# A change to a kernel

A Trainium2 kernel in Tile. Each change is traced through the code before it is run; then its result is given, and at the end why.

## The inputs

From the reference program:

~~~python
kernel_name = 'mk_seq_preln_d2_jaxref_r4_2d83eb'
~~~

The reference program's inputs, by name, type and shape:

~~~text
L0_attn_x: float32 [2, 1024, 512]
L0_attn_Wq: float32 [16, 512, 32]
L0_attn_bq: float32 [16, 32]
L0_attn_Wk: float32 [16, 512, 32]
L0_attn_bk: float32 [16, 32]
L0_attn_Wv: float32 [16, 512, 32]
L0_attn_bv: float32 [16, 32]
L0_attn_Wo: float32 [512, 512]
L0_attn_bo: float32 [512]
L0_ffn_gate_w: float32 [32, 512]
L0_ffn_w_gate_proj: float32 [32, 192, 512]
L0_ffn_w_up_proj: float32 [32, 192, 512]
L0_ffn_w_down_proj: float32 [32, 512, 192]
L1_attn_w_in: float32 [2048, 512]
L1_attn_w_param: float32 [2064, 512]
L1_attn_w_out: float32 [512, 1024]
L1_ffn_lut: float32 [16]
L1_ffn_gate_idx: int32 [1376, 512]
L1_ffn_up_idx: int32 [1376, 512]
L1_ffn_down_idx: int32 [512, 1376]
~~~

## The kernel

This version passes the check below. Parts that the changes do not touch are left out, as marked.

~~~python
from contextlib import ExitStack
from itertools import chain, islice
import concourse.bass as bass
import concourse.tile as tile
from concourse import mybir
from concourse._compat import with_exitstack
F32 = mybir.dt.float32
I32 = mybir.dt.int32
U32 = mybir.dt.uint32
BF16 = mybir.dt.bfloat16
AF = mybir.ActivationFunctionType
ALU = mybir.AluOpType
AX = mybir.AxisListType
PSUM = bass.MemoryType.PSUM
DRAM = bass.MemoryType.DRAM
P = 128
B, T, D = 2, 1024, 512
NT = B * T
NBLK = NT // P
NCC = D // P
LN_EPS = 1e-5
F32_MIN = -3.4028234663852886e38
H, DH = 16, 32
NG = H // 4
TBLK = T // P
E, I, TOPK = 32, 192, 8
NPAIR = E // 2
NHC = 2 * I // P
TT = 512
NTT = NT // TT
CAPB = 5
LASTB = 96
CAP = (CAPB - 1) * P + LASTB
FRONTB = 2
BACK = CAP - FRONTB * P
ROW = D + 1 + E
SH, SD, CT = 16, 64, 8
NHP = SH // 2
NCH = 8
ST = 128
NST = T // ST
NSEQ = ST // 64
SCH = ST // CT
FI, NLUT = 1376, 16
NFC = (FI + P - 1) // P
FTAIL = FI - (NFC - 1) * P
def _moments(nc, g, x_sb, blk, mv):
    stats = g["small"].tile([P, 6], F32, tag="ln_st", name="ln_st")
    nc.vector.bn_stats(stats, x_sb[:, blk, :])
    nc.vector.bn_aggr(mv, stats)
def _norms(nc, g, x_sb, blocks):
    n = len(blocks)
    mv = g["small"].tile([P, n, 2], F32, tag="ln_mv", name="ln_mv")
    for i, blk in enumerate(blocks):
        _moments(nc, g, x_sb, blk, mv[:, i, :])
    rstd = g["small"].tile([P, n], F32, tag="ln_rs", name="ln_rs")
    nc.scalar.activation(rstd, mv[:, :, 1], AF.Sqrt, bias=g["eps"])
    return mv, rstd
def _normed(nc, x_sb, i, blk, norms, pool, row):
    mv, rstd = norms
    xn = pool.tile([P, row[1]], F32, tag=row[0], name="ln_xn")[:, :D]
    nc.vector.tensor_scalar(
        xn, x_sb[:, blk, :], mv[:, i, 0:1], rstd[:, i : i + 1], ALU.subtract, ALU.mult
    )
    return xn
def _turn(nc, g, xn, blk, xnT, psum, tag):
    pt = psum.tile([P, NCC, P], F32, tag=tag, name="ln_pt")
    for cc in range(NCC):
        nc.tensor.transpose(pt[:, cc, :], xn[:, cc * P : (cc + 1) * P], g["ident"])
    nc.scalar.copy(xnT[:, :, blk * P : (blk + 1) * P], pt)
def _layer_norm(nc, g, x_sb, blocks, xnT, pool, psum, tag):
    norms = _norms(nc, g, x_sb, blocks)
    nc.vector.reciprocal(norms[1], norms[1])
    for i, blk in enumerate(blocks):
        xn = _normed(nc, x_sb, i, blk, norms, pool, ("ln_xn", D))
        _turn(nc, g, xn, blk, xnT, psum, tag)
class _Router:
    def __init__(self, tc, g, x_sb, a, pool, rows, acc, kept, left, ready):
        nc = tc.nc
        self.tc, self.g, self.x_sb, self.kept = tc, g, x_sb, kept
# ... lines 81 to 83 left out
        self.over = pool.tile([P, 1], I32, tag="over", name="over")
        self.wr = pool.tile([P, NCC, E], F32, tag="wr", name="wr")
        nc.scalar.dma_start(out=self.wr, in_=a["wr"])
        self.ones = pool.tile([P, P], F32, tag="ones", name="ones")
        nc.gpsimd.memset(self.ones, 1.0)
        self.before = pool.tile([P, P], F32, tag="before", name="before")
# ... lines 90 to 93 left out
        self.number = pool.tile([P, NBLK], I32, tag="number", name="number")
        nc.gpsimd.iota(self.number, pattern=[[P, NBLK]], base=0, channel_multiplier=1)
        self.spare = pool.tile([P, NBLK, TOPK], I32, tag="spare", name="spare")
# ... lines 97 to 100 left out
        self.first = pool.tile([P, E], I32, tag="first", name="first")
        nc.gpsimd.iota(self.first, pattern=[[CAP, E]], base=1, channel_multiplier=0)
        self.last = pool.tile([P, E], I32, tag="last", name="last")
        nc.gpsimd.iota(self.last, pattern=[[CAP, E]], base=CAP, channel_multiplier=0)
        self.room = pool.tile([P, E], F32, tag="room", name="room")
    def count(self, more):
        s = self.pool.tile([P, E], F32, tag="earlier", name="earlier", bufs=3)
        if self.earlier is None:
            self.tc.nc.vector.tensor_copy(s, more)
        else:
            self.tc.nc.vector.tensor_tensor(s, self.earlier, more, ALU.add)
        self.earlier = s
    def total(self, bank):
        total = bank("p", [P, E])
        self.tc.nc.tensor.matmul(total, lhsT=self.ones, rhs=self.earlier, start=True, stop=True)
        return total
    def second(self, bank):
        nc = self.tc.nc
        nc.vector.tensor_scalar(
            self.room, self.total(bank), -1.0, float(CAP), ALU.mult, ALU.add
        )
        nc.vector.tensor_scalar(self.room, self.room, float(BACK), None, ALU.min)
        self.earlier = None
    def route(self, blocks, wk, row_of, bank, apart=False):
        tc, g, x_sb = self.tc, self.g, self.x_sb
# ... lines 126 to 129 left out
        mv = g["small"].tile([P, n, 2], F32, tag="ln_mv", name="ln_mv")
        for i, blk in enumerate(blocks):
# ... lines 132 to 134 left out
        for to in (self.acc[0], self.kept):
            nc.sync.dma_start(
                out=to[b0 * P : (b0 + n) * P, :].rearrange("(n p) d -> p n d", p=P),
                in_=x_sb[:, b0 : b0 + n, :],
            )
        rstd = g["small"].tile([P, n], F32, tag="ln_rs", name="ln_rs")
        nc.scalar.activation(rstd, mv[:, :, 1], AF.Sqrt, bias=g["eps"])
        yield
        nc.vector.reciprocal(rstd, rstd)
        xr = []
        logits = wk.tile([P, n, E], F32, tag="logits", name="logits")
        for i, blk in enumerate(blocks):
            row = row_of(blk)
            xr.append(row)
            nc.vector.tensor_scalar(
                row[:, :D], x_sb[:, blk, :], mv[:, i, 0:1], rstd[:, i : i + 1],
# ... lines 151 to 155 left out
        for row in xr:
# ... lines 157 to 159 left out
            xT.append(wk.tile([P, NCC, P], F32, tag="rt_xT", name="rt_xT", bufs=n))
# ... lines 161 to 170 left out
        top = wk.tile([P, n, TOPK], F32, tag="top", name="top")
        left = wk.tile([P, n, E], F32, tag="left", name="left")
# ... lines 173 to 178 left out
        chosen = wk.tile([P, n, E], F32, tag="chosen", name="chosen")
# ... lines 180 to 192 left out
        valid = wk.tile([P, n, E], F32, tag="valid", name="valid")
        key = wk.tile([P, n, E], F32, tag="key", name="key")
        def each(t):
            return t.unsqueeze(1).to_broadcast([P, n, E])
# ... lines 197 to 204 left out
        slot = wk.tile([P, n, TOPK], F32, tag="slot", name="slot")
        for i in range(n):
            nc.vector.max(slot[:, i, :], key[:, i, :])
        idx = self.pool.tile([P, n, TOPK], U32, tag="idx", name="idx", bufs=3)
        none = wk.tile([P, n, TOPK], F32, tag="none", name="none")
# ... lines 210 to 213 left out
        ex = wk.tile([P, n, E], F32, tag="ex", name="ex")
# ... lines 215 to 220 left out
        den = wk.tile([P, n], F32, tag="den", name="den")
# ... lines 222 to 229 left out
        miss = wk.tile([P, n, E], F32, tag="miss", name="miss")
# ... lines 231 to 235 left out
        return blocks, xr, idx
    def send(self, routed, places, after=None):
        tc = self.tc
        blocks, xr, idx = routed
# ... lines 240 to 257 left out
    def finish(self, bank):
        nc = self.tc.nc
        more = self.pool.tile([P, E], F32, tag="more", name="more")
        nc.vector.tensor_tensor(more, self.total(bank), self.room, ALU.subtract)
        most = self.pool.tile([P, 1], F32, tag="most", name="most")
        nc.vector.tensor_reduce(most, more, AX.X, ALU.max)
        nc.vector.tensor_scalar(self.over, most, 0.0, None, ALU.is_gt)
def _after(tc, later, earlier, kind=mybir.DependencyClass.Sync):
    tc.add_manual_dep(
        later.ins, earlier.ins.name, mybir.DependencyInfo(kind, mybir.DependencyReason.DATA)
    )
def _attention(tc, g, x_sb, a, router, gates, load_gates, make_experts):
    nc = tc.nc
    rows, acc, ready = router.rows, router.acc, router.ready
    with ExitStack() as ctx:
        wp = ctx.enter_context(tc.tile_pool(name="at_w", bufs=1, side="right"))
        ps_f = ctx.enter_context(tc.tile_pool(name="at_ps_f", bufs=2, space=PSUM))
        dr = ctx.enter_context(tc.tile_pool(name="at_dr", bufs=2, space=DRAM))
        inner = ctx.enter_context(ExitStack())
        kv = inner.enter_context(tc.tile_pool(name="at_kv", bufs=1))
        wk = inner.enter_context(tc.tile_pool(name="at_wk", bufs=2))
        pp = inner.enter_context(tc.tile_pool(name="at_p", bufs=1))
        rp = inner.enter_context(tc.tile_pool(name="at_row", bufs=4))
        ps_s = inner.enter_context(tc.tile_pool(name="at_ps_s", bufs=4, space=PSUM))
        ps_y = inner.enter_context(tc.tile_pool(name="at_ps_y", bufs=2, space=PSUM))
        def load_x(blocks):
            for blk in blocks:
                nc.sync.dma_start(
                    out=x_sb[:, blk, :], in_=a["x"][blk * P : (blk + 1) * P, :]
                )
        w = {}
        def load_w(n, tag):
            w[n] = wp.tile([P, NCC, D], F32, tag=tag, name=n)
            nc.sync.dma_start(out=w[n], in_=a[n])
        def load_qk(n):
            w[n] = (
                gates.tile([P, NCC, 2 * I], F32, tag="wgu", name=n, bufs=2),
                wp.tile([P, NCC, P], F32, tag=n, name=n),
            )
            for t, c in zip(w[n], (0, 2 * I)):
                nc.sync.dma_start(out=t, in_=a[n][:, :, c : c + t.shape[2]])
        load_x(range(TBLK // 2))
        load_qk("wq")
        load_qk("wk")
        load_x(range(TBLK // 2, TBLK))
        load_w("wv", "wvo")
        load_x(range(TBLK, NBLK))
        cmask = wp.tile([P, P], F32, tag="cmask", name="cmask")
        nc.scalar.dma_start(out=cmask, in_=a["consts"][:, 3, :])
        bqk = wp.tile([P, 2, NG], F32, tag="bqk", name="bqk")
        nc.scalar.dma_start(out=bqk, in_=a["bqk"])
        bqs = wp.tile([P, NG], F32, tag="bqs", name="bqs")
        bvo = wp.tile([P, 2, D], F32, tag="bvo", name="bvo")
        for i in range(2):
            nc.scalar.dma_start(out=bvo[:, i, :], in_=a["bvo"][i].partition_broadcast(P))
        blank = rp.tile([P, ROW], F32, tag="row", name="blank")
        nc.gpsimd.memset(blank, 0.0)
        nob = wp.tile([P, 1], I32, tag="nob", name="nob")
        nc.gpsimd.iota(nob, pattern=[[0, 1]], base=NT, channel_multiplier=1)
        nc.gpsimd.tensor_copy(blank[:, D : D + 1], nob)
        def clear():
            for n in range(E * CAPB):
                yield rows[1 + n * P : 1 + (n + 1) * P, :], blank
            for n in range(NBLK + 1):
                yield acc[1][n * P : (n + 1) * P, :], blank[:, :D]
            yield acc[0][NT : NT + P, :], blank[:, :D]
        clearing = clear()
        def clear_some(n, after):
            for dst, src in islice(clearing, n):
                t = nc.sync.dma_start(out=dst, in_=src)
                _after(tc, t, after)
                if src is blank:
                    ready.append(t)
        qa = [kv.tile([P, 2, T], F32, tag=f"qa{i}", name=f"qa{i}") for i in range(2)]
        ka = [kv.tile([P, 2, T], F32, tag=f"ka{i}", name=f"ka{i}") for i in range(2)]
        nm = kv.tile([P, 4, P], F32, tag="nm", name="nm")
        xnT = kv.tile([P, NCC, T], F32, tag="xnT", name="xnT")
        v = kv.tile([P, TBLK, H // 2, 3, DH], F32, tag="v", name="v")
        nc.gpsimd.memset(v[:, :, :, 1, :], 1.0)
        nc.gpsimd.memset(nm, 0.0)
        for i in range(2):
            for r in (DH, 3 * DH):
                nc.gpsimd.tensor_copy(
                    ka[i][r : r + DH],
                    g["ident"][r : r + DH, r : r + 2].unsqueeze(2).to_broadcast([DH, 2, T]),
                )
        def normalise(b):
            for grp in range(TBLK // 4):
                blocks = range(b * TBLK + grp * 4, b * TBLK + grp * 4 + 4)
                norms = _norms(nc, g, x_sb, blocks)
                yield
                nc.vector.reciprocal(norms[1], norms[1])
                before = None
                for i, blk in enumerate(blocks):
                    xn = _normed(nc, x_sb, i, blk, norms, rp, ("row", ROW))
                    if before:
                        _turn(nc, g, *before, xnT, ps_f, "f")
                    before = xn, blk % TBLK
                    yield
                _turn(nc, g, *before, xnT, ps_f, "f")
                yield
        def output_bias(b):
            for blk in range(b * TBLK, (b + 1) * TBLK):
                tc.keep_in_program_order(
                    nc.gpsimd.tensor_tensor(
                        x_sb[:, blk, :], x_sb[:, blk, :], bvo[:, 1, :], ALU.add
                    )
                )
                yield
        def project_v(b):
            for sb in range(TBLK):
                pv = ps_f.tile([P, D], F32, tag="f", name="pv")
                for cc in range(NCC):
                    nc.tensor.matmul(
                        pv,
                        lhsT=xnT[:, cc, sb * P : (sb + 1) * P],
                        rhs=w["wv"][:, cc, :],
                        start=cc == 0,
                        stop=cc == NCC - 1,
                    )
                nc.vector.tensor_tensor(
                    v[:, sb, :, 0:3:2, :],
                    pv.rearrange("p (h k d) -> p h k d", k=2, d=DH),
                    bvo[:, 0, :].rearrange("p (h k d) -> p h k d", k=2, d=DH),
                    ALU.add,
                )
                yield
        def project_qk(i):
            b, gi = divmod(i, NG)
            q, k = qa[i % 2], ka[i % 2]
            for r in (DH, 3 * DH):
                nc.gpsimd.memset(q[r : r + DH], 0.0)
            for hf in range(2):
                tok = slice(hf * 512, (hf + 1) * 512)
                for s, (dst, wn) in enumerate(((q, "wq"), (k, "wk"))):
                    pq = ps_f.tile([P, 512], F32, tag="f", name="pq")
                    for cc in range(NCC):
                        nc.tensor.matmul(
                            pq,
                            lhsT=w[wn][gi // 3][:, cc, gi % 3 * P : (gi % 3 + 1) * P],
                            rhs=xnT[:, cc, hf * 512 : (hf + 1) * 512],
                            start=cc == 0,
                            stop=cc == NCC - 1,
                        )
                    for j in range(4):
                        r, to = j * DH, (j % 2) * 2 * DH
                        o = dst[to : to + DH, j // 2, tok]
                        scale = (DH**-0.5, 1.0)[s]
                        if j % 2:
                            bias = (bqs, bqk[:, 1])[s][r : r + DH, gi : gi + 1]
                            nc.scalar.activation(
                                o, pq[r : r + DH], AF.Identity, bias=bias, scale=scale
                            )
                        else:
                            bias = bqk[r : r + DH, s, gi : gi + 1]
                            nc.vector.tensor_scalar(
                                o, pq[r : r + DH], bias, scale, ALU.add, ALU.mult
                            )
                    yield
        mxs = {}
# ... lines 418 to 432 left out
        def maxima(i, psum, tag):
            q, k = qa[i % 2], ka[i % 2]
            mx = mxs[i] = g["small"].tile(
                [P, TBLK, 2, 2, 4], F32, tag="mx", name="mx", bufs=2
            )
            nc.gpsimd.memset(mx, F32_MIN)
            piece = {}
            for unit in units:
                sp = [psum.tile([P, 512], F32, tag=tag, name="sp") for _ in range(2)]
                at = []
                c0 = 0
                for tb, pr, k0, k1 in unit:
                    c1 = c0 + (k1 - k0) * P
                    at.append((c0, c1))
                    for hh in range(2):
                        half = slice(hh * 64, hh * 64 + 64)
                        nc.tensor.matmul(
                            sp[hh][:, c0:c1],
                            lhsT=q[half, pr, tb * P : (tb + 1) * P],
                            rhs=k[half, pr, k0 * P : k1 * P],
                            start=True,
                            stop=True,
                        )
                    c0 = c1
                for hh in range(2):
                    for (tb, pr, k0, k1), (c0, c1) in zip(unit, at):
                        m = mx[:, tb, pr, hh]
                        if k1 == tb + 1:
                            c1 -= P
                            junk = wk.tile([P, P], F32, tag="junk", name="junk", bufs=1)
                            nc.vector.tensor_tensor_reduce(
                                out=junk, in0=sp[hh][:, c1 : c1 + P], in1=cmask,
                                scale=1.0, scalar=F32_MIN, op0=ALU.add, op1=ALU.max,
                                accum_out=m[:, 3:4],
                            )
                        if c1 > c0:
                            n = piece[tb, pr, hh] = piece.get((tb, pr, hh), -1) + 1
                            nc.vector.tensor_reduce(
                                m[:, n : n + 1], sp[hh][:, c0:c1], AX.X, ALU.max
                            )
                yield
        def fold(i, hf):
# ... lines 475 to 482 left out
            pt = ps_s.tile([P, 4, P], F32, tag="s", name="nm_ps")
# ... lines 484 to 492 left out
        turn = [0]
        division = iter(())
        def finish(i, qt, y):
            gi = i % NG
            sums = dr.tile([4, 512], F32, tag="sums", name="sums")
            inv = dr.tile([4, 512], F32, tag="inv", name="inv")
            raw = wk.tile([P, 2, 512], F32, tag="raw", name="raw", bufs=1)
# ... lines 500 to 504 left out
            sm = g["small"].tile([P, 16], F32, tag="sm", name="sm", bufs=2)
# ... lines 506 to 509 left out
            rb = wk.tile([P, 2, 512], F32, tag="rb", name="rb", bufs=1)
# ... lines 511 to 522 left out
        def scores(i, qt, kb):
# ... lines 524 to 526 left out
            for j in range(4):
                half = slice((j % 2) * 64, (j % 2) * 64 + 64)
                st = ps_s.tile([P, 512], F32, tag="s", name="st")
# ... lines 530 to 538 left out
                if n < TBLK:
                    pT = router.pool.tile([P, ROW], F32, tag=f"row{n}", name="pT")[:, :512]
                else:
                    pT = pp.tile([P, 512], F32, tag=f"p{n}", name="pT")
# ... lines 543 to 569 left out
        def project_out(b, y):
            for tb in range(TBLK):
                po = ps_f.tile([P, D], F32, tag="f", name="po")
                for cc in range(NCC):
                    nc.tensor.matmul(
                        po, lhsT=y[:, cc, tb * P : (tb + 1) * P], rhs=w["wo"][:, cc, :],
                        start=cc == 0, stop=cc == NCC - 1,
                    )
                blk = b * TBLK + tb
                nc.vector.tensor_tensor(x_sb[:, blk, :], x_sb[:, blk, :], po, ALU.add)
                yield
        def run(steps):
            for _ in steps:
                pass
        def route_first():
            ready, sent = [], []
            def bank(tag, shape):
                return ps_f.tile(shape, F32, tag="f", name="rt_" + tag)
            def row_of(blk):
                return rp.tile([P, ROW], F32, tag="row", name="row")
            def routing():
                for blk in range(0, TBLK, 2):
                    while blk > 2 * len(sent) + 2:
                        yield
                    routed = yield from router.route([blk, blk + 1], wk, row_of, bank)
                    ready.append(router.send(routed, range(TOPK)))
                    yield
            def sending():
                for _ in range(TBLK // 2):
                    while not ready:
                        yield
                    yield from ready.pop(0)
                    sent.append(True)
            return routing(), sending()
        def route_last(y):
            experts = make_experts()
            psum = ctx.enter_context(tc.tile_pool(name="rt_ps", bufs=1, space=PSUM))
            router.mask = None
            experts.banks = {"g": (psum, "g", 3), "t": (psum, "t", 2), "o": (ps_f, "f", 2)}
            def bank(tag, shape):
                if tag == "t":
                    return psum.tile(shape, F32, tag="t", name="rt_t", bufs=2)
                return psum.tile(shape, F32, tag="p", name="rt_" + tag)
            def row_of(blk):
                return router.pool.tile(
                    [P, ROW], F32, tag=f"row{blk % TBLK}", name="row"
                )
# ... lines 617 to 620 left out
            for i, blocks in enumerate(parts):
                sk = ctx.enter_context(tc.tile_pool(name=f"rt_wk{i}", bufs=1))
                routes.append(router.route(blocks, sk, row_of, bank, apart=True))
            routed = {}
            def go(r, n=1):
                for _ in range(n):
                    done = advance(routes[r])
                    if done:
                        routed[r] = done[0]
                        run(router.send(routed[r], range(places[r])))
# ... lines 631 to 649 left out
        def advance(routing):
            try:
                next(routing)
            except StopIteration as end:
                return [end.value] if end.value else []
            return []
        def first_groups():
            run(normalise(0))
            nc.vector.tensor_scalar(bqs, bqk[:, 0, :], DH**-0.5, None, ALU.mult)
            run(project_qk(0))
            other = chain(project_v(0), project_qk(1))
            for u, _ in enumerate(maxima(0, ps_s, "s")):
                if u % 3:
                    next(other)
            run(fold(0, 0))
            run(fold(0, 1))
            load_w("wo", "wvo")
        def group(i, beside, sending):
            b, gi = divmod(i, NG)
            if gi == 0:
                yT[0] = wp.tile([P, NG, T], F32, tag="yT", name="yT")
# ... lines 671 to 675 left out
            def one(n):
                nonlocal y
                qt, kb = blocks[n]
                if kb == 0:
                    y = [ps_y.tile([P, 512], F32, tag="y", name="y") for _ in range(2)]
                values(i, qt, kb, made[n], y)
# ... lines 682 to 754 left out
def _look_up(tc, g, a, pool, lut, ffn_w):
# ... lines 756 to 766 left out
    def load(n, width, src, dst):
        idx = pool.tile([P, half], I32, tag="idx", name="idx", bufs=2)[:n, :width]
        nc.sync.dma_start(out=idx, in_=src)
        return idx
    def shorten(idx, n, width, src, dst):
        short = pool.tile([P, half], BF16, tag="short", name="short", bufs=2)[:n, :width]
        nc.scalar.copy(short, idx)
        return short
# ... lines 775 to 777 left out
    for i, (n, width, src, dst) in enumerate(pieces):
        more = pieces[i + 1 : i + 2]
        acc = pool.tile([P, half], F32, tag="acc", name="acc", bufs=2)[:n, :width]
        for k in range(NLUT):
# ... lines 782 to 785 left out
            else:
                hit = pool.tile([P, half], BF16, tag="hit", name="hit", bufs=2)[:n, :width]
# ... lines 788 to 800 left out
def _expert_gates(tc, a, loaded):
    nc = tc.nc
    HB = P // 2
    def load(e, pool, bufs):
        wgu = pool.tile([P, NCC, 2 * I], F32, tag="wgu", name="wgu", bufs=bufs)
# ... lines 806 to 818 left out
class _Experts:
# ... lines 820 to 829 left out
        self.xg, self.wds, self.turned, self.made = {}, {}, {}, {}
        self.turn = 0
        self.both = False
    def bank(self, kind, shape, name):
        pool, tag, bufs = self.banks[kind]
        return pool.tile(shape, F32, tag=tag, name=name, bufs=bufs)
    def expert(self, p):
        return E - 1 - self.order[p][0]
    def of_block(self, p, j):
        return LASTB if j == CAPB - FRONTB - 1 else P
    def columns(self, p):
        return self.blocks(p) * P - self.order[p][1] * (P - LASTB)
    def blocks(self, p):
        return (FRONTB, CAPB - FRONTB)[self.order[p][1]]
    def load_rows(self, p):
# ... lines 845 to 848 left out
        xg = self.wk.tile([P, CAPB - FRONTB, ROW], F32, tag="xg", name="xg", bufs=3)[:, :n]
        needed = [
            s for sent in self.router.sent[: 1 + back] for s in chain(*sent[: E - e])
        ]
# ... lines 853 to 871 left out
    def load_weights(self, n):
# ... lines 873 to 877 left out
        HB = P // 2
        nc = self.tc.nc
        wd = self.wds[n] = self.dw.tile([P, 2, D], F32, tag="wd", name="wd", bufs=4)
# ... lines 881 to 885 left out
    def begin_turn(self, p):
# ... lines 887 to 890 left out
        xgT = self.wk.tile([P, NCC, most * P], F32, tag="xgT", name="xgT", bufs=2)
        tok = self.wk.tile([P, most], U32, tag="tok", name="tok", bufs=4)[:, :n]
        rw = self.wk.tile([P, most], F32, tag="rw", name="rw", bufs=4)[:, :n]
# ... lines 894 to 898 left out
        self.turned[p] = xgT, tok, rw
    def turn_block(self, p, j):
        if p >= len(self.order) or j >= self.blocks(p):
            return
        nc, xg, xgT = self.tc.nc, self.xg[p], self.turned[p][0]
        pt = self.bank("t", [P, NCC, P], "xg_ps")
        m = self.of_block(p, j)
        for cc in range(NCC):
            nc.tensor.transpose(
                pt[:, cc, :m], xg[:m, j, cc * P : (cc + 1) * P], self.g["ident"][:m, :m]
            )
        nc.scalar.copy(xgT[:, :, j * P : j * P + m], pt[:, :, :m])
    def gates(self, p, m):
        nc = self.tc.nc
        HB = P // 2
        cols = self.columns(p)
        xgT, wgu = self.turned[p][0], self.loaded[self.expert(p)]
# ... lines 916 to 922 left out
        if m == 0:
            hT = self.wk.tile([P, most], F32, tag="hT", name="hT", bufs=2)
            hU = self.wk.tile([P, FRONTB * P], F32, tag="hU", name="hU", bufs=2)
            s = self.wk.tile([P, most], F32, tag="s", name="s", bufs=3)
# ... lines 927 to 931 left out
        else:
            hU = self.made[p][1]
            s = self.wk.tile([P, most], F32, tag="s", name="s", bufs=3)
# ... lines 935 to 939 left out
    def down(self, p):
# ... lines 941 to 943 left out
        HB, HD = P // 2, D // 2
        n = self.blocks(p)
        hT, hU, _ = self.made[p]
        wd, (_, tok, rw) = self.wds[self.order[p][0]], self.turned[p]
# ... lines 948 to 957 left out
        for j, o, cols, _ in pieces:
# ... lines 959 to 969 left out
        for j, o in sums:
            y = self.wk.tile([P, D], F32, tag="y", name="y", bufs=6)
# ... lines 972 to 1022 left out
    def rest(self, sends, fetch):
        tc, a = self.tc, self.a
        nc = tc.nc
        with ExitStack() as ctx:
            def pool(name, bufs, space=None):
                kw = {} if space is None else {"space": space}
                return ctx.enter_context(
                    tc.tile_pool(name=name, bufs=bufs, reuse_waits="tile", **kw)
                )
# ... lines 1032 to 1039 left out
            def send(k):
                for routed, places in sends:
                    if places == [k]:
                        for _ in self.router.send(routed, places, self.first):
                            pass
# ... lines 1045 to 1065 left out
def _left_over(tc, g, kept, a, left, acc):
    nc = tc.nc
    with ExitStack() as ctx:
        wp = ctx.enter_context(tc.tile_pool(name="ex_w", bufs=1))
        wk = ctx.enter_context(tc.tile_pool(name="ex_wk", bufs=1))
        ps_g = ctx.enter_context(tc.tile_pool(name="ex_ps_g", bufs=3, space=PSUM))
        ps_u = ctx.enter_context(tc.tile_pool(name="ex_ps_u", bufs=3, space=PSUM))
        ps_o = ctx.enter_context(tc.tile_pool(name="ex_ps_o", bufs=2, space=PSUM))
        dr = ctx.enter_context(tc.tile_pool(name="ex_dr", bufs=1, space=DRAM))
        wT = dr.tile([E, NT], F32, tag="wT", name="wT")
        for grp in range(NBLK // 4):
            lw = wk.tile([P, 4, E], F32, tag="lw", name="lw")
# ... lines 1078 to 1081 left out
            pt = ps_o.tile([P, P], F32, tag="o", name="wt_ps")
            nc.tensor.transpose(pt, lw.rearrange("p b e -> p (b e)"), g["ident"])
            wt = wk.tile([P, P], F32, tag="wt", name="wt")
# ... lines 1085 to 1088 left out
        for tt in range(NTT):
            blocks = range(TT // P)
            tok = slice(tt * TT, (tt + 1) * TT)
            x = wk.tile([P, TT // P, D], F32, tag="x", name="x")
            nc.sync.dma_start(out=x, in_=kept[tok, :].rearrange("(n p) d -> p n d", p=P))
            sums = wk.tile([P, TT // P, D], F32, tag="sums", name="sums")
            nc.sync.dma_start(out=sums, in_=acc[tok, :].rearrange("(n p) d -> p n d", p=P))
            xnT = wk.tile([P, NCC, TT], F32, tag="xnT", name="xnT")
# ... lines 1097 to 1101 left out
            for pair in range(NPAIR):
                w = {}
                for n, m in (("wg", 2 * I), ("wu", 2 * I), ("wd", D)):
                    w[n] = wp.tile([P, NCC if n != "wd" else NHC, m], F32, tag=n, name=n)
                    nc.sync.dma_start(out=w[n], in_=a[n][pair])
                rw = wk.tile([P, NHC, TT], F32, tag="rw", name="rw")
# ... lines 1108 to 1112 left out
                hT = wk.tile([P, NHC, TT], F32, tag="hT", name="hT")
                for c in range(NHC):
                    pg = ps_g.tile([P, TT], F32, tag="g", name="pg")
                    pu = ps_u.tile([P, TT], F32, tag="u", name="pu")
# ... lines 1117 to 1125 left out
                    s = wk.tile([P, TT], F32, tag="s", name="s", bufs=2)
# ... lines 1127 to 1129 left out
                for j, blk in enumerate(blocks):
                    po = ps_o.tile([P, D], F32, tag="o", name="po")
# ... lines 1132 to 1138 left out
def _state_space(tc, g, a, w, acc, x3, then, big, last):
    nc = tc.nc
    HB = P // 2
    NROW = B * SCH
    with ExitStack() as ctx:
        def pool(name, bufs, space=None):
            kw = {} if space is None else {"space": space}
            return ctx.enter_context(
                tc.tile_pool(name=name, bufs=bufs, reuse_waits="tile", **kw)
            )
# ... lines 1149 to 1151 left out
        ps_f = pool("ss_ps_f", 2, PSUM)
# ... lines 1153 to 1156 left out
        mask = one.tile([P, P], F32, tag="mask", name="mask")
        nc.vector.tensor_scalar(mask, tri, 1.0, 1e30, ALU.subtract, ALU.mult)
        def block(st, b):
            return (b * T + st * ST) // P
        xs, xT, cs_rows, csT, gate, ft = {}, {}, {}, {}, {}, {}
        def prepare(st):
            x = xs[st] = xp.tile([P, B, D], F32, tag="x", name="x", bufs=3)
            part = wk.tile([P, B, D], F32, tag="part", name="part", bufs=1)
# ... lines 1165 to 1168 left out
            mv = g["small"].tile([P, B, 2], F32, tag="ln_mv", name="ln_mv")
            for b in range(B):
                nc.vector.tensor_tensor(x[:, b, :], x[:, b, :], part[:, b, :], ALU.add)
                stats = g["small"].tile([P, 6], F32, tag="ln_st", name="ln_st")
                nc.vector.bn_stats(stats, x[:, b, :])
                nc.vector.bn_aggr(mv[:, b, :], stats)
            rstd = g["small"].tile([P, B], F32, tag="ln_rs", name="ln_rs")
# ... lines 1176 to 1178 left out
            t = xT[st] = xp.tile([P, NCC, B, ST], F32, tag="xT", name="xT")
            for b in range(B):
                xn = wk.tile([P, D], F32, tag="xn", name="xn")
# ... lines 1182 to 1185 left out
                pt = ps_t.tile([P, NCC, P], F32, tag="t", name="xn_ps")
# ... lines 1187 to 1190 left out
            pd = ps_t.tile([P, B, SH], F32, tag="t", name="dt_ps")
# ... lines 1192 to 1197 left out
            dt = wk.tile([P, B, SH], F32, tag="dt", name="dt", bufs=1)
            nc.vector.tensor_copy(dt, pd)
            dt_rows = dr.tile([B, ST, SH], F32, tag="dt_rows", name="dt_rows")
            nc.sync.dma_start(out=dt_rows.rearrange("b p h -> p b h"), in_=dt)
            d = wk.tile([NROW, P], F32, tag="d", name="d", bufs=1)
# ... lines 1203 to 1205 left out
            neg = wk.tile([NROW, P], F32, tag="neg", name="neg", bufs=1)
# ... lines 1207 to 1211 left out
            la = wk.tile([NROW, P], F32, tag="la", name="la", bufs=1)
            def order(ap):
                return ap.rearrange("n (t h) -> n h t", t=CT)
# ... lines 1215 to 1218 left out
            pt = ps_t.tile([P, NROW], F32, tag="t", name="la_ps")
            nc.tensor.transpose(pt, la, g["ident"][:NROW, :NROW])
            laT = wk.tile([P, NROW], F32, tag="laT", name="laT", bufs=1)
            nc.vector.tensor_copy(laT, pt)
            pc = ps_t.tile([P, P + NROW], F32, tag="t", name="cs_ps")
            nc.tensor.matmul(pc[:NROW, :P], lhsT=laT, rhs=tri, start=True, stop=True)
            nc.tensor.matmul(pc[:, P:], lhsT=tri, rhs=laT, start=True, stop=True)
            c = csT[st] = wk.tile([P, NROW], F32, tag="csT", name="csT", bufs=3)
            nc.vector.tensor_copy(c, pc[:, P:])
            nc.vector.tensor_copy(la, pc[:NROW, :P])
            rows = cs_rows[st] = dr.tile([B, NSEQ, NCH, P], F32, tag="cs_rows", name="cs_rows")
            nc.sync.dma_start(out=rows.rearrange("b s c p -> (b s c) p"), in_=la)
            yield
        def features(st):
            f = ft[st] = {}
            def group(wn, c0):
                pf = ps_f.tile([P, B, ST], F32, tag="f", name="pf")
                for cc in range(NCC):
                    nc.tensor.matmul(
                        pf, lhsT=w[wn][:, cc, c0 : c0 + P], rhs=xT[st][:, cc],
                        start=cc == 0, stop=cc == NCC - 1,
                    )
                return pf
            for n, wn in (("b", "wb"), ("c", "wc"), ("x", "win")):
                f[n] = big.tile([P, SCH, SH, CT], F32, tag="ft_" + n, name="ft_" + n)
# ... lines 1244 to 1257 left out
            gate[st] = big.tile([P, B, NHP, ST], F32, tag="gate", name="gate")
            for hp in range(NHP):
# ... lines 1260 to 1264 left out
                yield
        def rows_of(c):
            return [(s, b, b * SCH + s * NCH + c) for s in range(NSEQ) for b in range(B)]
        def begin(k):
            st, c = divmod(k, NCH)
            f = ft[st]
            csb = wk.tile([P, NSEQ, B, P], F32, tag="csb", name="csb", bufs=3)
# ... lines 1272 to 1275 left out
            pt = ps_t.tile([P, 2, NSEQ, P], F32, tag="t", name="bx_ps")
# ... lines 1277 to 1279 left out
            bx = wk.tile([P, 2, NSEQ, B, SD], F32, tag="bx", name="bx")
            nc.scalar.copy(bx.rearrange("p k s b d -> p k s (b d)"), pt)
            dec = wk.tile([P, NSEQ, B, P], F32, tag="dec", name="dec")
# ... lines 1283 to 1289 left out
            if c < NCH - 1:
                xd = wk.tile([P, NSEQ, B, SD], F32, tag="xd", name="xd")
# ... lines 1292 to 1296 left out
            if c > 0:
                ec = wk.tile([P, NSEQ, P], F32, tag="ec", name="ec")
# ... lines 1299 to 1301 left out
                cd = wk.tile([P, NSEQ, P], F32, tag="cd", name="cd")
                nc.gpsimd.tensor_tensor(cd, f["c"][:, c :: NCH, :], ec, ALU.mult)
            return bx, dec, xd, cd, ec
        def weights(k, dec):
            st, c = divmod(k, NCH)
            f = ft[st]
            ps_cb = [
                ps_c.tile([P, NSEQ, P], F32, tag=f"cb{b}", name=f"cb{b}") for b in range(B)
# ... lines 1310 to 1318 left out
            wgt = wk.tile([P, NSEQ, B, P], F32, tag="wgt", name="wgt")
# ... lines 1320 to 1323 left out
        def products(k, bx, xd, cd, ec, wgt):
            st, c = divmod(k, NCH)
            last = c == NCH - 1
            if not last:
                ps_st = ps_c.tile([P, NSEQ, SD], F32, tag="st", name="ps_st")
# ... lines 1329 to 1335 left out
            ps_y = ps_c.tile([P, NSEQ, P], F32, tag="y", name="ps_y")
# ... lines 1337 to 1355 left out
            if not last:
                new = wk.tile([P, NSEQ, SD], F32, tag="state", name="state")
# ... lines 1358 to 1375 left out
        def project_out(st):
            for b in range(B):
                po = ps_t.tile([P, D], F32, tag="t", name="so")
# ... lines 1379 to 1388 left out
        def step(it, n=1):
            for _ in range(n):
                next(it, None)
        first, second, feats = prepare(0), prepare(1), features(0)
        for of, n in ((first, 2), (feats, 6), (first, 1), (second, 1), (feats, 6), (first, 1),
                      (second, 1), (feats, 4), (second, 1), (feats, 6), (second, 1), (feats, 11)):
# ... lines 1395 to 1428 left out
        for _ in project_out(NST - 1):
            step(lasts)
class _FeedForward:
    def __init__(self, tc, g, x3, out, big):
        self.tc, self.g, self.x3, self.out, self.big = tc, g, x3, out, big
        self.hT, self.xT = {}, {}
    def rows(self, fc):
        return FTAIL if fc == NFC - 1 else P
    def tokens(self, tt):
        return [b * TBLK + 2 * tt + i for i in range(2) for b in range(B)]
    def load(self, x, blocks):
        for j, blk in enumerate(blocks):
            self.tc.nc.sync.dma_start(
                out=x[:, j, :], in_=self.x3[blk * P : (blk + 1) * P, :]
            )
    def room(self, tt):
        self.xT[tt] = self.big.tile([P, NCC, TT], F32, tag="gate", name="f_xT")
        self.hT[tt] = [
            self.big.tile([P, 4, TT], F32, tag=f"ft_{n}", name="f_hT") for n in "bcx"
        ]
    def unit(self, tt, fc, pool, tag):
        nc = self.tc.nc
        wg, wu, _ = self.weights
        n = self.rows(fc)
        p = [q.tile([P, TT], F32, tag=k, name="p" + k) for q, k in self.banks]
# ... lines 1454 to 1459 left out
        s = pool.tile([P, TT], F32, tag=tag, name="s")
# ... lines 1461 to 1464 left out
    def begin(self, wk, psum):
        nc, g = self.tc.nc, self.g
        for i in range(2):
            x = wk.tile([P, B, D], F32, tag="part", name="part", bufs=1)
# ... lines 1469 to 1483 left out
    def rest(self):
        tc, g, nc = self.tc, self.g, self.tc.nc
        with ExitStack() as ctx:
            def pool(name, bufs, space=None):
                kw = {} if space is None else {"space": space}
                return ctx.enter_context(
                    tc.tile_pool(name=name, bufs=bufs, reuse_waits="tile", **kw)
                )
# ... lines 1492 to 1496 left out
            def rows_of(tt):
                x = wk.tile([P, TT // P, D], F32, tag="x", name="x")
                self.load(x, self.tokens(tt))
                return x
            def normalise(tt):
                x = rows_of(tt)
                self.room(tt)
                _layer_norm(nc, g, x, range(TT // P), self.xT[tt], wk, ps_t, "t")
                return x
            def down(tt, x):
                for j, blk in enumerate(self.tokens(tt)):
                    po = ps_o.tile([P, D], F32, tag="o", name="po")
# ... lines 1509 to 1530 left out
def kernel_body(ctx: ExitStack, tc: tile.TileContext, a: dict, out: bass.AP):
    nc = tc.nc
    const = ctx.enter_context(tc.tile_pool(name="const", bufs=1))
    small = ctx.enter_context(tc.tile_pool(name="small", bufs=4))
    dram = ctx.enter_context(tc.tile_pool(name="dram", bufs=1, space=DRAM))
    ident = const.tile([P, P], F32, tag="ident", name="ident")
    nc.scalar.dma_start(out=ident, in_=a["consts"][:, 0, :])
    eps = const.tile([P, 1], F32, tag="eps", name="eps")
    nc.vector.memset(eps, LN_EPS)
    lut = const.tile([P, NLUT], F32, tag="lut", name="lut")
    nc.scalar.dma_start(out=lut, in_=a["lut"][0].partition_broadcast(P))
    g = {
        "small": small, "eps": eps, "ident": ident, "lut": lut,
    }
    rows = dram.tile([1 + E * CAP + NT * TOPK, ROW], F32, tag="rows", name="rows")
    acc = [dram.tile([NT + P, D], F32, tag=f"acc{i}", name=f"acc{i}") for i in range(2)]
    kept = dram.tile([NT, D], F32, tag="kept", name="kept")
    x3 = dram.tile([NT, D], F32, tag="x3", name="x3")
    ffn_w = {
        "wg": dram.tile([P, NCC, FI], F32, tag="f_wg", name="f_wg"),
        "wu": dram.tile([P, NCC, FI], F32, tag="f_wu", name="f_wu"),
        "wd": dram.tile([P, NFC - 1, D], F32, tag="f_wd", name="f_wd"),
        "wd_tail": dram.tile([FTAIL, D], F32, tag="f_wdt", name="f_wdt"),
    }
    left = dram.tile([NT, E], F32, tag="left", name="left")
    first = ExitStack()
    pool = first.enter_context(tc.tile_pool(name="route", bufs=1))
    with tc.tile_pool(name="tokens", bufs=1, side="right") as tok:
        x_sb = tok.tile([P, NBLK, D], F32, tag="x", name="x_sb")
        router = _Router(tc, g, x_sb, a, pool, rows, acc, kept, left, [])
        gates = first.enter_context(tc.tile_pool(name="se_w", bufs=1))
        loaded = {}
        load_gates = _expert_gates(tc, a, loaded)
        def make_experts():
            pools = [
                first.enter_context(tc.tile_pool(name=n, bufs=1, reuse_waits="tile"))
                for n in ("se_wk", "se_dw")
            ]
            return _Experts(tc, g, a, router, pools, gates, load_gates, loaded)
# ... lines 1570 to 1572 left out
    wo = second.enter_context(
        tc.tile_pool(name="ss_wo", bufs=1, side="right", reuse_waits="tile")
    )
    third = ExitStack()
    wf = third.enter_context(
        tc.tile_pool(name="ss_wf", bufs=1, side="right", reuse_waits="tile")
    )
    w = {n: wf.tile([P, NCC, m], F32, tag=n, name=n)
         for n, m in (("wb", SH * SD), ("wc", SH * SD), ("win", 2 * SH * SD))}
    w["wout"] = wo.tile([P, NHP, D], F32, tag="wout", name="wout")
    w["tri"] = wo.tile([P, P], F32, tag="tri", name="tri")
    w["wdt"] = wo.tile([P, NCC, SH], F32, tag="wdt", name="wdt")
    def fetch():
        for n in ("wb", "wc", "win"):
            for c in range(0, w[n].shape[2], 512):
                yield nc.sync.dma_start(
                    out=w[n][:, :, c : c + 512], in_=a[n][:, :, c : c + 512]
                )
        yield nc.sync.dma_start(out=w["wout"], in_=a["wout"])
        yield nc.sync.dma_start(out=w["tri"], in_=a["consts"][:, 1, :])
        yield nc.sync.dma_start(out=w["wdt"], in_=a["wdt"])
# ... lines 1594 to 1597 left out
    some = nc.values_load(router.over[0:1, 0:1], min_val=0, max_val=1)
# ... lines 1599 to 1601 left out
    def last_weights():
        third.close()
        lw = second.enter_context(
            tc.tile_pool(name="ff_w", bufs=1, side="right", reuse_waits="tile")
        )
        wg = lw.tile([P, NCC, FI], F32, tag="wg", name="wg")
        wu = lw.tile([P, NCC, FI], F32, tag="wu", name="wu")
# ... lines 1609 to 1611 left out
        wd = lw.tile([P, NFC, D], F32, tag="wd", name="wd")
# ... lines 1613 to 1615 left out
    big = second.enter_context(tc.tile_pool(name="ss_big", bufs=2, reuse_waits="tile"))
# ... lines 1617 to 1620 left out
def _constants():
    import numpy as np
    head, tok = np.divmod(np.arange(P), CT)
    time = tok * SH + head
    tri = (time[:, None] <= time[None, :]).astype(np.float32)
    strict = (time[:, None] > time[None, :]).astype(np.float32)
    causal = np.triu(np.full((P, P), F32_MIN, np.float32), k=1)
    return np.ascontiguousarray(
        np.stack([np.eye(P, dtype=np.float32), tri, strict, causal], axis=1)
    )
# ... lines 1631 to 1633 left out
    def rows(m):
        k, n = m.shape
        return m.reshape(k // P, P, n).transpose(1, 0, 2)
    def heads(w):
        return rows(w.transpose(1, 0, 2).reshape(D, H * DH))
    def experts(w):
        return w.reshape(NPAIR, 2 * I, NCC, P).transpose(0, 3, 2, 1)
# ... lines 1641 to 1670 left out
def kernel(**inputs):
# ... lines 1672 to 1678 left out
    for name, arr in layout(inputs).items():
        arrays[f"in_{name}_dram"] = arr
        aps[name] = nc.dram_tensor(
            f"in_{name}_dram", arr.shape, _mybir.dt.from_np(arr.dtype), kind="ExternalInput"
        ).ap()
    out = nc.dram_tensor("out_0_dram", (NT, D), F32, kind="ExternalOutput").ap()
# ... lines 1685 to 1689 left out
~~~

## The check

Each version is built for the chip and then run in the instruction-level simulator with its race detector on. The run must end, and the outputs must be finite and agree with the reference within bounds. A version can fail by a data race, a semaphore race, a deadlock, NaN or inf, wrong values, a read of memory that it has not written, or a refusal by the build. The simulator fills memory that was never written with NaN and refuses most reads of bytes that still belong to an earlier tile. Tile gives a tile its slot at its first write; tiles of one tag take their slots in the order in which the code first writes them, while other ready work may be reordered; a deadlock over slots is found when the kernel is built.

## Change 1, to the kernel above

~~~diff
--- before.py
+++ after.py
@@ -19,6 +19,7 @@
 NBLK = NT // P
 NCC = D // P
 LN_EPS = 1e-5
+EXP_LN = "natural_log_exp_and_others"
 F32_MIN = -3.4028234663852886e38
 H, DH = 16, 32
 NG = H // 4
@@ -48,13 +49,19 @@
     stats = g["small"].tile([P, 6], F32, tag="ln_st", name="ln_st")
     nc.vector.bn_stats(stats, x_sb[:, blk, :])
     nc.vector.bn_aggr(mv, stats)
-def _norms(nc, g, x_sb, blocks):
+def _inverse(nc, g, rstd, var):
+    nc.scalar.activation(rstd, var, AF.Ln, bias=g["eps"])
+    nc.scalar.activation(rstd, rstd, AF.Exp, scale=-0.5)
+def _norms(nc, g, x_sb, blocks, root=True):
     n = len(blocks)
     mv = g["small"].tile([P, n, 2], F32, tag="ln_mv", name="ln_mv")
     for i, blk in enumerate(blocks):
         _moments(nc, g, x_sb, blk, mv[:, i, :])
     rstd = g["small"].tile([P, n], F32, tag="ln_rs", name="ln_rs")
-    nc.scalar.activation(rstd, mv[:, :, 1], AF.Sqrt, bias=g["eps"])
+    if root:
+        nc.scalar.activation(rstd, mv[:, :, 1], AF.Sqrt, bias=g["eps"])
+    else:
+        _inverse(nc, g, rstd, mv[:, :, 1])
     return mv, rstd
 def _normed(nc, x_sb, i, blk, norms, pool, row):
     mv, rstd = norms
@@ -138,9 +145,8 @@
                 in_=x_sb[:, b0 : b0 + n, :],
             )
         rstd = g["small"].tile([P, n], F32, tag="ln_rs", name="ln_rs")
-        nc.scalar.activation(rstd, mv[:, :, 1], AF.Sqrt, bias=g["eps"])
+        _inverse(nc, g, rstd, mv[:, :, 1])
         yield
-        nc.vector.reciprocal(rstd, rstd)
         xr = []
         logits = wk.tile([P, n, E], F32, tag="logits", name="logits")
         for i, blk in enumerate(blocks):
@@ -296,10 +302,9 @@
             )
             for t, c in zip(w[n], (0, 2 * I)):
                 nc.sync.dma_start(out=t, in_=a[n][:, :, c : c + t.shape[2]])
-        load_x(range(TBLK // 2))
+        load_x(range(TBLK))
         load_qk("wq")
         load_qk("wk")
-        load_x(range(TBLK // 2, TBLK))
         load_w("wv", "wvo")
         load_x(range(TBLK, NBLK))
         cmask = wp.tile([P, P], F32, tag="cmask", name="cmask")
@@ -333,29 +338,78 @@
         nm = kv.tile([P, 4, P], F32, tag="nm", name="nm")
         xnT = kv.tile([P, NCC, T], F32, tag="xnT", name="xnT")
         v = kv.tile([P, TBLK, H // 2, 3, DH], F32, tag="v", name="v")
-        nc.gpsimd.memset(v[:, :, :, 1, :], 1.0)
-        nc.gpsimd.memset(nm, 0.0)
-        for i in range(2):
+        def ones_of(i):
             for r in (DH, 3 * DH):
-                nc.gpsimd.tensor_copy(
+                yield nc.gpsimd.tensor_copy(
                     ka[i][r : r + DH],
                     g["ident"][r : r + DH, r : r + 2].unsqueeze(2).to_broadcast([DH, 2, T]),
                 )
+        for r in (DH, 3 * DH):
+            nc.vector.memset(qa[0][r : r + DH], 0.0)
+        for _ in ones_of(0):
+            pass
+        def set_once(after):
+            for t in chain(
+                ones_of(1),
+                [nc.gpsimd.memset(nm, 0.0), nc.gpsimd.memset(v[:, :, :, 1, :], 1.0)],
+            ):
+                _after(tc, t, after)
+        def moments(blocks):
+            mv = g["small"].tile([P, len(blocks), 2], F32, tag="ln_mv", name="ln_mv")
+            for i, blk in enumerate(blocks):
+                _moments(nc, g, x_sb, blk, mv[:, i, :])
+            return mv
+        def inverse(mv):
+            rstd = g["small"].tile([P, mv.shape[1]], F32, tag="ln_rs", name="ln_rs")
+            _inverse(nc, g, rstd, mv[:, :, 1])
+            return mv, rstd
+        def normalise_first():
+            pairs = [range(i, i + 2) for i in range(0, TBLK, 2)]
+            norms, xn = [], {}
+            def measure(n):
+                norms.append(inverse(moments(pairs[n])))
+            def row_of(blk):
+                n, i = divmod(blk, 2)
+                xn[blk] = _normed(nc, x_sb, i, blk, norms[n], rp, ("row", ROW))
+            def turn(blk):
+                _turn(nc, g, xn.pop(blk), blk, xnT, ps_f, "f")
+            measure(0)
+            measure(1)
+            for n in range(2):
+                for blk in pairs[n]:
+                    row_of(blk)
+                for blk in pairs[n]:
+                    turn(blk)
+                measure(n + 2)
+            for blk in range(4, 7):
+                row_of(blk)
+            yield
+            turn(4)
+            row_of(7)
+            for blk in range(5, 8):
+                turn(blk)
+            yield
         def normalise(b):
-            for grp in range(TBLK // 4):
-                blocks = range(b * TBLK + grp * 4, b * TBLK + grp * 4 + 4)
-                norms = _norms(nc, g, x_sb, blocks)
+            halves = [range(b * TBLK + n, b * TBLK + n + 4) for n in (0, 4)]
+            mv = moments(halves[0])
+            yield
+            before = None
+            for n, blocks in enumerate(halves):
+                norms = inverse(mv)
+                if before:
+                    _turn(nc, g, *before, xnT, ps_f, "f")
+                    before = None
+                if n == 0:
+                    mv = moments(halves[1])
                 yield
-                nc.vector.reciprocal(norms[1], norms[1])
-                before = None
                 for i, blk in enumerate(blocks):
                     xn = _normed(nc, x_sb, i, blk, norms, rp, ("row", ROW))
                     if before:
                         _turn(nc, g, *before, xnT, ps_f, "f")
                     before = xn, blk % TBLK
                     yield
-                _turn(nc, g, *before, xnT, ps_f, "f")
-                yield
+            _turn(nc, g, *before, xnT, ps_f, "f")
+            yield
         def output_bias(b):
             for blk in range(b * TBLK, (b + 1) * TBLK):
                 tc.keep_in_program_order(
@@ -386,7 +440,10 @@
             b, gi = divmod(i, NG)
             q, k = qa[i % 2], ka[i % 2]
             for r in (DH, 3 * DH):
-                nc.gpsimd.memset(q[r : r + DH], 0.0)
+                if i:
+                    cleared = nc.gpsimd.memset(q[r : r + DH], 0.0)
+                    if i == 1:
+                        _after(tc, cleared, turned[0])
             for hf in range(2):
                 tok = slice(hf * 512, (hf + 1) * 512)
                 for s, (dst, wn) in enumerate(((q, "wq"), (k, "wk"))):
@@ -414,7 +471,7 @@
                                 o, pq[r : r + DH], bias, scale, ALU.add, ALU.mult
                             )
                     yield
-        mxs = {}
+        mxs, turned = {}, []
         units = [[]]
         room = 4
         for tb, pr in (
@@ -654,9 +711,14 @@
                 return [end.value] if end.value else []
             return []
         def first_groups():
-            run(normalise(0))
-            nc.vector.tensor_scalar(bqs, bqk[:, 0, :], DH**-0.5, None, ALU.mult)
-            run(project_qk(0))
+            first, features = normalise_first(), project_qk(0)
+            next(first)
+            turned.append(nc.vector.tensor_scalar(bqs, bqk[:, 0, :], DH**-0.5, None, ALU.mult))
+            set_once(turned[0])
+            for _ in range(2):
+                next(features)
+            run(first)
+            run(features)
             other = chain(project_v(0), project_qk(1))
             for u, _ in enumerate(maxima(0, ps_s, "s")):
                 if u % 3:
@@ -1537,6 +1599,7 @@
     nc.scalar.dma_start(out=ident, in_=a["consts"][:, 0, :])
     eps = const.tile([P, 1], F32, tag="eps", name="eps")
     nc.vector.memset(eps, LN_EPS)
+    nc.scalar.preload_act_table_set(EXP_LN)
     lut = const.tile([P, NLUT], F32, tag="lut", name="lut")
     nc.scalar.dma_start(out=lut, in_=a["lut"][0].partition_broadcast(P))
     g = {
~~~

### Trace

1. The diff, hunk by hunk.
 - `EXP_LN` is a new string.
 - `_inverse` is new, and `_norms` gains `root=True`.
 - `route` replaces Sqrt and `reciprocal` with `_inverse` on `ln_rs`.
 - `load_x` takes all eight blocks before wq and wk.
 - Set-up is split: `qa[0]` is cleared on VectorE, `ones_of(0)` runs at once, and `set_once` covers `ka[1]`, `nm` and `v`.
 - `moments`, `inverse` and `normalise_first` are new, and `normalise` is rewritten (tags `ln_mv`, `ln_rs`, rp `row`, PSUM `f`).
 - `project_qk` skips clearing for i=0 and adds a dependency for i=1.
 - `turned` is a new list, and `first_groups` interleaves its steps.
 - `preload_act_table_set` is a new call.

2. `_inverse`: Ln gives ln(var + eps), then Exp with scale -0.5 gives (var + eps)^-0.5. That is what Sqrt plus `reciprocal` gave. The argument is at least 1e-5, so Ln is finite. Is any reciprocal left over or lost? In `route` the `reciprocal` line goes together with the Sqrt. `_layer_norm` calls `_norms` with root true and keeps its reciprocal. The new `normalise` has no reciprocal and uses `inverse`. Each printed path inverts exactly once. The in-place Exp reads what Ln wrote on the same engine, and Tile tracks that tile dependency.

3. `preload_act_table_set(EXP_LN)`: the Trainium skill's ScalarE page lists the set `natural_log_exp_and_others` as holding both exp and ln, with cheap functions such as copy in every set. A later function outside the set gets its own table load from the compiler. The call takes no tile. Its builder definition is not printed, so nothing is claimed about it beyond the name being a real set.

4. `load_x(range(TBLK))`: the blocks written are the same, 0..7 and then 8..15. Only the position of the wq and wk transfers moves. No reader changes.

5. Who writes each set-up region before its first read?
 - `qa[0]` partitions 32..63 and 96..127: VectorE memset at set-up. `project_qk(0)` writes the other rows, `to` = 0 and 64. `maxima(0)` then reads both halves of 64, all written.
 - `ka[0]`: `ones_of(0)` is drained by the `for` loop.
 - `ka[1]`, `nm` and `v` column 1: `set_once(turned[0])` drains `ones_of(1)`, and the two memsets are issued when the list is built. This stands before `project_v(0)`, `project_qk(1)` and `fold(0, 0)` in `first_groups`.
 - `qa[1]`: cleared at i=1 inside `project_qk(1)`; for i=2 and above the clearing is unchanged.

 All regions are covered.

6. Could the manual dependencies form a cycle? `_after(tc, t, after)` makes GpSimd instructions wait on the `tensor_scalar` that writes `bqs`. That VectorE instruction needs only the `bqk` DMA and its place in the queue. Ahead of it stand row writes and moments of blocks 0..6, which need x, the ScalarE inverses and row slots freed by transposes. None of those needs `ka[1]`, `nm`, `v` or `qa[1]`. The i=1 clearing indexes `turned[0]`, which was appended before `other` is advanced. No cycle arises.

7. `normalise_first` and the rp `row` slots: bufs=4, and `blank` holds one until its clearing DMAs have run, so three remain.
 - Pair 0 writes rows 0 and 1, turns both, and both are released. Pair 1 does the same for rows 2 and 3.
 - Then rows 4, 5 and 6 are live at once: three, plus `blank`, gives four.
 - Row 7 is a fourth row. Does it wait on something behind it? `turn(4)` is written before `row_of(7)`, so row 4's release comes from earlier PE work. It needs one PSUM `f` slot, which is freed by the evacuation of an earlier `pq`; VectorE and ScalarE evacuations of hf=0 precede `row_of(7)` in the code.

 It fits exactly, with no circular wait.

8. The statistics tags: `small` has bufs=4. Measures 0 and 1 come first, 2 after pair 0's turns, and 3 after pair 1's. Even with all of them live that is four `ln_mv` and four `ln_rs`. `ln_st` is consumed at once. Indices: `divmod(7, 2)` = (3, 1), so `norms[3]` exists before row 7; block 4 uses `norms[2]`, which was made at n=0. Shapes are [P,2,2] and [P,2], the latter from `mv.shape[1]`, matching column i of 0 or 1.

9. The interleaving: the first `next(first)` stops after row 6 is written, with blocks 0..3 turned, so xnT columns 0..511 are filled. `project_qk` yields inside the `s` loop, so two `next(features)` calls do hf=0 for q and then k. These read `xnT[:, cc, 0:512]` only. `bqs` is written before them. `run(first)` turns 4..7, and only then does `run(features)` read columns 512..1023. No column is read unwritten.

10. `normalise(b)` step count: formerly (1+4+1)·2 = 12 yields. Now one after the first moments, (1+4) twice, and one at the end: 12 as well. The last turn falls in step 12 in both. At n=0, `inverse(mv)` uses half 0 and `mv` is then rebound to half 1; at n=1 the second half's `mv` is used. Block 3's pending row is turned before the second half's first row, and `before` is cleared, so nothing is turned twice. Turns of the first half shift by a step and never ahead of the old order, so earlier xnT readers keep their place. The consumer in `group` is left out; with the total kept, an advance of 12 steps still finishes it.

11. `normalise` slots: two `ln_mv` and two `ln_rs` live at most, out of four. Rows: at most the pending one and the new one, plus `blank`, is three of four. A routing overlapping it in unseen lines cannot be counted here, but `route_first` handles batch 0's finished residual and draws its rows one pair at a time.

12. Operands: VectorE memset at partitions 32 and 96 over 32 partitions in SBUF is legal. GpSimd touches no PSUM in the new lines. ScalarE reads and writes SBUF tiles. PSUM tags and sizes are unchanged: [P,4,128] fp32 is one 2 KiB bank. SBUF does not grow.

13. Weighing: no certain fault was found. The riskiest access is row 7's slot beside `blank`, closed by `turn(4)` standing before `row_of(7)`. After it comes the read of half of xnT, closed by `for _ in range(2): next(features)` matching hf=0. What remains uncertain is the unprinted preload call and the left-out consumers of `normalise`. The forecast is that the version passes.

Verdict before the run: it passes the check (chance of passing: 85 in 100).

### Result

The version passed the check. It also gave the right result on a Trainium2 chip.

## Why change 1 passed

A near version deadlocked:

~~~text
DeadlockException: Deadlock detected!
Tile mx_1268 (needed by I-1269, InstMemset from kernel.py::494) is waiting for a slot of tag 'mx' (without tag= or offset=, a tile's tag is its name) of pool 'small' (bufs=2); all of that tag's slots are held by mx_329, mx_648.
Tile ln_xn_262 (needed by I-263, InstTensorScalarPtr from kernel.py::69) is waiting for a slot of tag 'row' of pool 'at_row' (bufs=4); all of that tag's slots are held by blank_166, ln_xn_256, ln_xn_258, ln_xn_260.
Tile ln_pt_287 (needed by I-288, InstMatmult from kernel.py::76) is waiting for a slot of tag 'f' of pool 'at_ps_f' (bufs=2); all of that tag's slots are held by pq_269, pq_278.
[cut]
~~~

From that version to this one:

~~~diff
--- before.py
+++ after.py
@@ -369,23 +369,24 @@
             def measure(n):
                 norms.append(inverse(moments(pairs[n])))
-            def rows_of(n):
-                for i, blk in enumerate(pairs[n]):
-                    xn[blk] = _normed(nc, x_sb, i, blk, norms[n], rp, ("row", ROW))
-            def turn(n):
-                for blk in pairs[n]:
-                    _turn(nc, g, xn.pop(blk), blk, xnT, ps_f, "f")
+            def row_of(blk):
+                n, i = divmod(blk, 2)
+                xn[blk] = _normed(nc, x_sb, i, blk, norms[n], rp, ("row", ROW))
+            def turn(blk):
+                _turn(nc, g, xn.pop(blk), blk, xnT, ps_f, "f")
             measure(0)
             measure(1)
-            rows_of(0)
-            turn(0)
-            measure(2)
-            rows_of(1)
-            turn(1)
-            measure(3)
-            rows_of(2)
-            rows_of(3)
-            yield
-            turn(2)
-            turn(3)
+            for n in range(2):
+                for blk in pairs[n]:
+                    row_of(blk)
+                for blk in pairs[n]:
+                    turn(blk)
+                measure(n + 2)
+            for blk in range(4, 7):
+                row_of(blk)
+            yield
+            turn(4)
+            row_of(7)
+            for blk in range(5, 8):
+                turn(blk)
             yield
         def normalise(b):
~~~

The easiest place to break is the pool `rp`, tag `row`, with bufs=4. `blank` still holds one slot, as the near version's message shows with `blank_166`, so three remain. After pairs 0 and 1 are turned, `row_of` fills them with blocks 4, 5 and 6. Block 7 must take a slot that only the transposes of an earlier row release.

The near version wrote `rows_of(2)` and `rows_of(3)` before its `yield`, so a fourth live row was requested before any turn of blocks 4 to 7 and before `next(features)`. The message shows `ln_xn_262` waiting behind `blank_166` and three rows, and `ln_pt_287`, likely the first of the remaining turns, waiting behind `pq_269` and `pq_278`. Those pq tiles are read on VectorE and ScalarE; the VectorE reads are likely behind the stuck row write, which closes the cycle. `mx_1268` is likely a consequence.

Here the `yield` comes after `range(4, 7)`. Both `next(features)` calls then issue the evacuations, so the `f` slots can come free. `turn(4)` stands before `row_of(7)`, so row 4's slot is released by work written earlier. The rule, that a tile gets its slot at its first write, in code order within a tag, is given with the check; the slot holders come from the message.

The trace in hindsight. The forecast was right. Step 7 decided it: three rows beside `blank`, `turn(4)` before `row_of(7)`, and the hf=0 evacuations earlier in the code; the near version's message bears out the slot counts, and the diff shows the change of order. Step 6 is false in "row writes and moments of blocks 0..6": row writes reach block 6, but `measure(3)` has already taken moments of blocks 6 and 7, so moments cover 0..7; its conclusion stands. The recount of step 10, 12 yields before and after, holds. The result settles the preload call of step 3, whose builder code is not printed, and the left-out consumer of `normalise` in step 10. Step 11 on routing rows leans on the left-out `group`; the passing build settles that slots suffice.

To carry over. When tile writes of one tag are reordered to run ahead, count the slots including a long-lived holder such as `blank`, and check that the work releasing the next slot, with any PSUM slot it needs, is written before the write that waits for it.
